# Sampled-softmax loss with log-uniform correction over gathered embedding rows

A Trainium2 kernel in raw Bass, and a series of changes to it. Each change is traced through the code, then its result is given.

For 2048 rows in 16 tiles of 128, the kernel computes the log-sum-exp of one true and 1024 sampled logits, less the true logit. GpSimd gathers table rows by indirect DMA; TensorE transposes the sampled and input rows (`turn_w`, `turn_x`) and multiplies, so that `score` leaves negated sampled logits in one of three two-bank PSUM slots. ScalarE copies and negates the transposed groups (`negate_x`) and takes exponentials with their sums in `exps`; VectorE makes the low parts (`lower_x`), most of the log counts' arithmetic, the true dot products (`dot`) and, in `top_logit`, adds the hit mask and takes the row minimum. Each `masks[:, t, :]` is made either by ScalarE as a `square` and a `hit` or by VectorE in `make_mask`, as `ACT_MASKS` decides. Counting semaphores order the engines, and `link` makes VectorE wait for its own instruction where the next one depends on it.

## The reference

~~~python
import numpy as np
import jax
import jax.numpy as jnp
def _softmax(x, axis=-1):
    return jax.nn.softmax(x, axis=axis)
def _gelu(x):
    return jax.nn.gelu(x, approximate=True)
def _silu(x):
    return jax.nn.silu(x)
def _sigmoid(x):
    return jax.nn.sigmoid(x)
def _layernorm(x, axis=-1, eps=1e-05):
    m = jnp.mean(x, axis=axis, keepdims=True)
    v = jnp.var(x, axis=axis, keepdims=True)
    return (x - m) / jnp.sqrt(v + eps)
def _scatter_add(tgt, idx, src, axis=0):
    return tgt.at[idx].add(src)
def _segment_sum(src, seg, n):
    return jax.ops.segment_sum(src, seg, n)
kernel_name = 'mk_rec_standalone_d1_rec_r8_748985'
def setup_inputs(seed: int=0):
    np.random.seed(seed)
    _w = jnp.asarray
    def _rec_inputs():
        import jax
        import jax.numpy as jnp
        _rk = jax.random.key(seed)
        r_movie_id = jax.random.randint(jax.random.fold_in(_rk, 1), (2048, 1), 145, 999883, jnp.int32)
        r_target_movie_id = jax.random.randint(jax.random.fold_in(_rk, 2), (2048, 1), 238, 999973, jnp.int32)
        return (r_movie_id, r_target_movie_id)
    r_movie_id, r_target_movie_id = _rec_inputs()
    def _L0_rec_setup():
        import jax, jax.numpy as jnp
        import numpy as np
        VOCAB = 125000
        EMBED = 64
        BATCH = 1024
        NUM_SAMPLED = 1024
        NEG_INF = -1000000000.0
        def _log_uniform_expected_count(ids, num_sampled, range_max):
            idsf = ids.astype(jnp.float32)
            p = (jnp.log(idsf + 2.0) - jnp.log(idsf + 1.0)) / jnp.log(float(range_max) + 1.0)
            return -jnp.expm1(num_sampled * jnp.log1p(-p))
        key = jax.random.key(seed)
        k1, k2, k3, k4, k5, k6 = jax.random.split(key, 6)
        movie_id = jax.random.randint(k1, (BATCH, 1), 0, VOCAB, dtype=jnp.int32)
        target_movie_id = jax.random.randint(k2, (BATCH, 1), 0, VOCAB, dtype=jnp.int32)
        sampled_ids = jax.random.randint(k3, (NUM_SAMPLED,), 0, VOCAB, dtype=jnp.int32)
        front_emb = jax.random.normal(k4, (VOCAB, EMBED), dtype=jnp.float32) * 0.05
        after_emb = jax.random.normal(k5, (VOCAB, EMBED), dtype=jnp.float32) * 0.05
        after_bias = jax.random.normal(k6, (VOCAB,), dtype=jnp.float32) * 0.05
        return {'movie_id': movie_id, 'target_movie_id': target_movie_id, 'sampled_ids': sampled_ids, 'front_emb': front_emb, 'after_emb': after_emb, 'after_bias': after_bias}
    _L0_rec_all = _L0_rec_setup()
    _L0_rec_in = {k: v for k, v in _L0_rec_all.items() if k in ('sampled_ids', 'front_emb', 'after_emb', 'after_bias')}
    del _L0_rec_all
    return {'r_movie_id': r_movie_id, 'r_target_movie_id': r_target_movie_id, 'L0_rec_sampled_ids': _L0_rec_in['sampled_ids'], 'L0_rec_front_emb': _L0_rec_in['front_emb'], 'L0_rec_after_emb': _L0_rec_in['after_emb'], 'L0_rec_after_bias': _L0_rec_in['after_bias']}
def reference(r_movie_id, r_target_movie_id, L0_rec_sampled_ids, L0_rec_front_emb, L0_rec_after_emb, L0_rec_after_bias):
    import jax
    import jax.numpy as jnp
    def _L0_rec_ref(movie_id, target_movie_id, sampled_ids, front_emb, after_emb, after_bias):
        import jax, jax.numpy as jnp
        import numpy as np
        VOCAB = 125000
        EMBED = 64
        BATCH = 1024
        NUM_SAMPLED = 1024
        NEG_INF = -1000000000.0
        def _log_uniform_expected_count(ids, num_sampled, range_max):
            idsf = ids.astype(jnp.float32)
            p = (jnp.log(idsf + 2.0) - jnp.log(idsf + 1.0)) / jnp.log(float(range_max) + 1.0)
            return -jnp.expm1(num_sampled * jnp.log1p(-p))
        inputs = front_emb[movie_id[:, 0]]
        labels = target_movie_id[:, 0]
        true_w = after_emb[labels]
        true_b = after_bias[labels]
        samp_w = after_emb[sampled_ids]
        samp_b = after_bias[sampled_ids]
        true_logits = jnp.sum(inputs * true_w, axis=-1) + true_b
        sampled_logits = jnp.einsum('bd,sd->bs', inputs, samp_w) + samp_b
        true_logits = true_logits - jnp.log(_log_uniform_expected_count(labels, NUM_SAMPLED, VOCAB))
        sampled_logits = sampled_logits - jnp.log(_log_uniform_expected_count(sampled_ids, NUM_SAMPLED, VOCAB))[None, :]
        hits = sampled_ids[None, :] == labels[:, None]
        sampled_logits = jnp.where(hits, sampled_logits + NEG_INF, sampled_logits)
        logits = jnp.concatenate([true_logits[:, None], sampled_logits], axis=1)
        loss = jax.nn.logsumexp(logits, axis=1) - logits[:, 0]
        return loss
    y = _L0_rec_ref(r_movie_id, r_target_movie_id, L0_rec_sampled_ids, L0_rec_front_emb, L0_rec_after_emb, L0_rec_after_bias)
    return y
_drawn_inputs = setup_inputs
def setup_inputs(seed=0):
    import zlib
    import numpy as np
    out = dict(_drawn_inputs(seed))
    spreads = {}
    factors = {'L0_rec_front_emb': 8.0, 'L0_rec_after_emb': 8.0, 'L0_rec_after_bias': 7.005}
    for name, (base, spread) in spreads.items():
        noise = np.random.default_rng([zlib.crc32(name.encode()), seed]).standard_normal(out[name].shape)
        drawn = base * np.exp(spread * noise) if base else spread * noise
        out[name] = jnp.asarray(drawn.astype(out[name].dtype))
    for name, factor in factors.items():
        out[name] = (out[name] * factor).astype(out[name].dtype)
    return out
~~~

## The kernel

This version passes the check below.

~~~python
import math
import numpy as np
import concourse.bass as bass
from concourse import mybir
from concourse.alu_op_type import AluOpType as ALU
from contextlib import ExitStack
P = 128
VOCAB = 125000
EMBED = 64
AUG = EMBED + 1
SAMPLES = 1024
BATCH = 2048
SAMPLE_TILES = SAMPLES // P
TILES = BATCH // P
NEG_INF = -1e9
SLOTS = 3
X_GROUPS = [(0, 1), (1, 2)] + [(t, t + 2) for t in range(2, TILES, 2)]
ACT_MASKS = (0, 2, 4, 6, 8, 10, 11, 13, 15)
QUARTERS = 4
GROUP = 4
BANK = 512
CORR = SAMPLE_TILES + TILES
SQRT_HALF = 0.70710677
LOG_P = (0.070376836, -0.1151461, 0.116769984)
LOG_Q = (-0.12420141, 0.14249323, -0.16668057)
LOG_R = (0.20000714, -0.24999994, 0.3333333)
LN2_LOW, LN2_HIGH = -0.00021219444, 0.6933594
def log_uniform_loss(nc, ids, sample_row, front, after, out):
    f32, i32 = mybir.dt.float32, mybir.dt.int32
    ACT = mybir.ActivationFunctionType
    AX = mybir.AxisListType
    ctx = ExitStack()
    with ctx:
        def sb(name, shape, dt=f32):
            return ctx.enter_context(nc.sbuf_tensor(name, shape, dt))
        def sem(name):
            return ctx.enter_context(nc.semaphore(name))
        LAB = SAMPLE_TILES
        MOV = SAMPLE_TILES + TILES
        COLS = MOV + TILES
        id_cols = sb("id_cols", [P, COLS], i32)
        wrap = sb("wrap", [P, COLS])
        wrapped = sb("wrapped", [P, COLS])
        rows = sb("rows", [P, COLS], i32)
        label = sb("label", [P, TILES])
        neg_label = sb("neg_label", [P, TILES])
        sample_ids = sb("sample_ids", [P, SAMPLES], i32)
        ident = sb("ident", [P, P])
        big = sb("big", [P, 1])
        ln_big = sb("ln_big", [P, 1])
        w_rows = sb("w_rows", [P, SAMPLE_TILES, AUG])
        x_rows = sb("x_rows", [P, TILES, AUG])
        t_rows = sb("t_rows", [P, TILES, AUG])
        f32r = mybir.dt.float32r
        wT_high = sb("wT_high", [P, SAMPLES], f32r)
        wT_low = sb("wT_low", [P, SAMPLES], f32r)
        xT = sb("xT", [P, BATCH // P * P], f32r)
        b_cols = sb("b_cols", [P, SAMPLE_TILES])
        b_split = sb("b_split", [P, SAMPLE_TILES, 2], f32r)
        b_parts = sb("b_parts", [P, SAMPLES], f32r)
        ones = sb("ones", [P, P], f32r)
        masks = sb("masks", [P, TILES, SAMPLES])
        prod = sb("prod", [P, TILES, AUG])
        x12 = sb("x12", [P, 2 * CORR])
        expo = sb("expo", [P, 2 * CORR], i32)
        mant_i = sb("mant_i", [P, 2 * CORR], i32)
        small = sb("small", [P, 2 * CORR])
        expf = sb("expf", [P, 2 * CORR])
        mk = sb("mk", [P, 2 * CORR])
        r = sb("r", [P, 2 * CORR])
        r2 = sb("r2", [P, 2 * CORR])
        r3 = sb("r3", [P, 2 * CORR])
        pa = sb("pa", [P, 2 * CORR])
        pq = sb("pq", [P, 2 * CORR])
        pr = sb("pr", [P, 2 * CORR])
        half = sb("half", [P, 2 * CORR])
        logs = sb("logs", [P, 2 * CORR])
        diff = sb("diff", [P, CORR])
        tt = sb("tt", [P, CORR])
        ser = sb("ser", [P, CORR])
        et = sb("et", [P, CORR])
        quot = sb("quot", [P, CORR])
        sel = sb("sel", [P, CORR], i32)
        neg_id = sb("neg_id", [P, CORR])
        log_count = sb("log_count", [P, CORR])
        row_max = sb("row_max", [P, 2, TILES])
        sums = sb("sums", [P, TILES])
        dots = sb("dots", [P, TILES])
        top = sb("top", [P, TILES])
        shifted = sb("shifted", [P, 2, TILES])
        weights = sb("weights", [P, 2, TILES])
        total = sb("total", [P, TILES])
        log_total = sb("log_total", [P, TILES])
        loss = sb("loss", [P, TILES])
        psum = ctx.enter_context(nc.psum_tensor("psum", [P, 8, BANK], f32))
        def logits(t):
            return psum[:, 2 * (t % SLOTS):2 * (t % SLOTS) + 2, :].rearrange("p a n -> p (a n)")
        def x_bank(g):
            return 2 * SLOTS + g % 2
        def x_arrived(g):
            return sum(16 * (b - a) for a, b in X_GROUPS[g % 2:g + 1:2])
        def x_cols(g):
            a, b = X_GROUPS[g]
            return slice(a * P, b * P)
        ids_in = sem("ids_in")
        row_in = sem("row_in")
        rows_ok = sem("rows_ok")
        consts_ok = sem("consts_ok")
        ident_step = sem("ident_step")
        ident_ok = sem("ident_ok")
        labels_ok = sem("labels_ok")
        w_in = [sem(f"w_in{q}") for q in range(QUARTERS)]
        x_in = [sem(f"x_in{k}") for k in range(2)]
        t_in = [sem(f"t_in{k}") for k in range(GROUP)]
        step = sem("step")
        t_ready = sem("t_ready")
        et_ok = sem("et_ok")
        quot_ok = sem("quot_ok")
        log_count_ok = sem("log_count_ok")
        w_turned = sem("w_turned")
        wT_high_ok = sem("wT_high_ok")
        wT_low_ok = sem("wT_low_ok")
        b_split_ok = sem("b_split_ok")
        b_turned = sem("b_turned")
        b_parts_ok = sem("b_parts_ok")
        x_high_ok = sem("x_high_ok")
        x_turned = sem("x_turned")
        xT_ok = sem("xT_ok")
        logits_ok = sem("logits_ok")
        act_mask = sem("act_mask")
        act_square = sem("act_square")
        dve_mask = sem("dve_mask")
        max_ok = sem("max_ok")
        exp_ok = sem("exp_ok")
        dot_ok = sem("dot_ok")
        shifted_ok = sem("shifted_ok")
        weights_ok = sem("weights_ok")
        total_ok = sem("total_ok")
        log_ok = sem("log_ok")
        loss_ok = sem("loss_ok")
        out_ok = sem("out_ok")
        on_act = lambda t: t in ACT_MASKS
        act_masks = [t for t in range(TILES) if on_act(t)]
        dve_masks = [t for t in range(TILES) if not on_act(t)]
        block = ctx.enter_context(nc.Block())
        @block.sync
        def _(sp):
            sp.dma_start(id_cols[:, :], ids).then_inc(ids_in, 16)
            sp.dma_start(sample_ids[:, :], sample_row.rearrange("(a n) -> a n", a=1).to_broadcast([P, SAMPLES])).then_inc(row_in, 16)
            sp.wait_ge(loss_ok, 1)
            sp.dma_start(out.rearrange("(p t) -> p t", t=TILES), loss[:, :]).then_inc(out_ok, 16)
            sp.wait_ge(out_ok, 16)
        @block.gpsimd
        def _(pool):
            pool.memset(ident[:, :], 0.0).then_inc(ident_step, 1)
            pool.memset(x_rows[:, :, EMBED], 1.0).then_inc(consts_ok, 1)
            pool.memset(ones[:, :].bitcast(f32), 1.0).then_inc(consts_ok, 1)
            pool.memset(b_parts[:, :].bitcast(f32), 0.0).then_inc(consts_ok, 1)
            pool.wait_ge(ident_step, 1)
            pool.affine_select(out=ident[:, :], in_=ident[:, :], compare_op=ALU.not_equal, fill=1.0,
                               base=0, pattern=[[-1, P]], channel_multiplier=1).then_inc(ident_ok, 1)
            def gather(dst, table, col):
                return pool.indirect_dma_start(dst, None, table,
                                               bass.IndirectOffsetOnAxis(ap=rows[:, col:col + 1], axis=0))
            def x_group(g):
                if g >= 2:
                    pool.wait_ge(x_in[g % 2], x_arrived(g - 2))
                for t in range(*X_GROUPS[g]):
                    gather(x_rows[:, t, 0:EMBED], front, MOV + t).then_inc(x_in[g % 2], 16)
            def true_row(t):
                g, k = divmod(t, GROUP)
                if g:
                    pool.wait_ge(t_in[k], 16 * g)
                gather(t_rows[:, t, :], after, LAB + t).then_inc(t_in[k], 16)
            pool.wait_ge(rows_ok, 1)
            for j in range(SAMPLE_TILES):
                gather(w_rows[:, j, :], after, j).then_inc(w_in[j // 2], 16)
            for g in range(len(X_GROUPS)):
                x_group(g)
            for t in range(TILES):
                true_row(t)
        @block.tensor
        def _(pe):
            pe.wait_ge(ident_ok, 1)
            pe.wait_ge(consts_ok, 3)
            def turn_x(g):
                pe.wait_ge(x_in[g % 2], x_arrived(g))
                if g >= 2:
                    pe.wait_ge(xT_ok, g - 1)
                for i, t in enumerate(range(*X_GROUPS[g])):
                    m = nc.tensor.transpose(psum[0:EMBED, x_bank(g), i * P:(i + 1) * P], x_rows[:, t, 0:EMBED],
                                            ident[:, :])
                m.then_inc(x_turned, 1)
            def turn_w(q):
                pe.wait_ge(w_in[q], 32)
                for i in range(2):
                    m = nc.tensor.transpose(psum[0:EMBED, q, i * P:(i + 1) * P], w_rows[:, 2 * q + i, 0:EMBED],
                                            ident[:, :])
                m.then_inc(w_turned, 1)
            def turn_b(h):
                for i in range(4):
                    m = nc.tensor.transpose(psum[0:2, 4 + h, i * P:(i + 1) * P],
                                            b_split[:, 4 * h + i, :].bitcast(f32), ident[:, :])
                m.then_inc(b_turned, 1)
            def warm(n):
                for _ in range(n):
                    nc.tensor.matmul(psum[:, 7, :], ones[:, :], ones[:, 0:1].to_broadcast([P, BANK]), start=True, stop=True)
            for q in range(QUARTERS):
                turn_w(q)
                warm((2, 4, 4, 0)[q])
            pe.wait_ge(b_split_ok, 1)
            turn_b(0)
            turn_b(1)
            warm(1)
            turn_x(0)
            turn_x(1)
            def score(t):
                if t >= SLOTS:
                    pe.wait_ge(exp_ok, t - SLOTS + 1)
                for h in range(2):
                    part = slice(h * BANK, (h + 1) * BANK)
                    o = psum[:, 2 * (t % SLOTS) + h, :]
                    x = xT[:, t * P:(t + 1) * P]
                    nc.tensor.matmul(o, x, wT_high[:, part], start=True, stop=False)
                    nc.tensor.matmul(o, x, wT_low[:, part], start=False, stop=False)
                    m = nc.tensor.matmul(o, ones[:, :], b_parts[:, part], start=False, stop=True)
                m.then_inc(logits_ok, 1)
            pe.wait_ge(wT_low_ok, QUARTERS)
            pe.wait_ge(b_parts_ok, 2)
            for t in range(TILES):
                for g, (a, b) in enumerate(X_GROUPS):
                    if a == t:
                        pe.wait_ge(xT_ok, g + 1)
                score(t)
                if t == 0:
                    turn_x(2)
                elif t % 2 == 0 and t < TILES - 2:
                    turn_x(t // 2 + 2)
        @block.scalar
        def _(act):
            nc.scalar.preload_act_table_set("natural_log_exp_and_others")
            made = [0]
            def square(t):
                nc.scalar.activation(masks[:, t, :], sample_ids[:, :], ACT.Square,
                                     bias=neg_label[:, t:t + 1], scale=1.0).then_inc(act_square, 1)
            def hit(t):
                made[0] += 1
                act.wait_ge(act_square, made[0])
                nc.scalar.activation(masks[:, t, :], masks[:, t, :], ACT.Exp, bias=ln_big[:, 0:1],
                                     scale=-256.0).then_inc(act_mask, 1)
            act.wait_ge(consts_ok, 3)
            act.wait_ge(row_in, 16)
            act.wait_ge(labels_ok, 1)
            def copy_w(q):
                act.wait_ge(w_turned, q + 1)
                c = slice(2 * q * P, (2 * q + 2) * P)
                nc.scalar.copy(wT_high[0:EMBED, c], psum[0:EMBED, q, 0:2 * P])
                nc.scalar.copy(wT_high[EMBED:, c], psum[0:EMBED, q, 0:2 * P]).then_inc(wT_high_ok, 1)
            def copy_b(h):
                act.wait_ge(b_turned, h + 1)
                nc.scalar.copy(b_parts[0:2, h * BANK:(h + 1) * BANK], psum[0:2, 4 + h, :]).then_inc(b_parts_ok, 1)
            def negate_x(g):
                act.wait_ge(x_turned, g + 1)
                n = x_cols(g).stop - x_cols(g).start
                nc.scalar.mul(xT[0:EMBED, x_cols(g)], psum[0:EMBED, x_bank(g), 0:n], -1.0).then_inc(x_high_ok, 1)
            square(0)
            hit(0)
            square(2)
            copy_w(0)
            hit(2)
            act.wait_ge(t_ready, 1)
            nc.scalar.activation(et[:, :], tt[:, :], ACT.Exp, scale=-1.0).then_inc(et_ok, 1)
            copy_w(1)
            square(4)
            copy_w(2)
            act.wait_ge(quot_ok, 1)
            nc.scalar.activation(log_count[:, :], quot[:, :], ACT.Ln).then_inc(log_count_ok, 1)
            hit(4)
            copy_w(3)
            copy_b(0)
            copy_b(1)
            negate_x(0)
            negate_x(1)
            square(6)
            hit(6)
            negate_x(2)
            square(8)
            todo = {1: 10, 2: 11, 4: 13, 5: 15}
            def exps(t):
                act.wait_ge(max_ok, t + 1)
                nc.scalar.activation(logits(t), logits(t), ACT.Exp, bias=row_max[:, 0, t:t + 1], scale=-1.0,
                                     accum_out=sums[:, t:t + 1]).then_inc(exp_ok, 1)
            for u in range(TILES // 2):
                exps(2 * u)
                if u + 2 < TILES // 2:
                    negate_x(u + 3)
                if u in todo:
                    square(todo[u])
                exps(2 * u + 1)
                if u == 0:
                    hit(8)
                if u in todo:
                    hit(todo[u])
            act.wait_ge(shifted_ok, 1)
            nc.scalar.activation(weights[:, :, :], shifted[:, :, :], ACT.Exp).then_inc(weights_ok, 1)
            act.wait_ge(total_ok, 1)
            nc.scalar.activation(log_total[:, :], total[:, :], ACT.Ln).then_inc(log_ok, 1)
        @block.vector
        def _(dve):
            done = [0]
            V = nc.vector
            def make_mask(t):
                V.scalar_tensor_tensor(masks[:, t, :], sample_ids[:, :], label[:, t:t + 1],
                                       big[:, 0:1].to_broadcast([P, SAMPLES]), ALU.is_equal,
                                       ALU.mult).then_inc(dve_mask, 1)
            def link(ins):
                done[0] += 1
                ins.then_inc(step, 1)
                dve.wait_ge(step, done[0])
            def lower_w(q):
                dve.wait_ge(wT_high_ok, q + 1)
                c = slice(2 * q * P, (2 * q + 2) * P)
                for half in (slice(0, EMBED), slice(EMBED, P)):
                    m = V.tensor_tensor(wT_low[half, c], psum[0:EMBED, q, 0:2 * P], wT_high[0:EMBED, c].bitcast(f32),
                                        ALU.subtract)
                m.then_inc(wT_low_ok, 1)
            def lower_x(g):
                dve.wait_ge(x_high_ok, g + 1)
                n = x_cols(g).stop - x_cols(g).start
                V.scalar_tensor_tensor(xT[EMBED:, x_cols(g)], psum[0:EMBED, x_bank(g), 0:n], -1.0,
                                       xT[0:EMBED, x_cols(g)].bitcast(f32), ALU.mult, ALU.subtract).then_inc(xT_ok, 1)
            dve.wait_ge(ids_in, 16)
            link(V.tensor_scalar(wrap[:, :], id_cols[:, :], 0.0, float(VOCAB), ALU.is_lt, ALU.mult))
            link(V.scalar_tensor_tensor(wrapped[:, :], id_cols[:, :], float(VOCAB - 1), wrap[:, :], ALU.min, ALU.add))
            V.tensor_scalar(rows[:, :], wrapped[:, :], 0.0, None, ALU.max).then_inc(rows_ok, 1)
            V.memset(big[:, :], -NEG_INF)
            V.memset(ln_big[:, :], math.log(-NEG_INF))
            V.tensor_scalar(label[:, :], id_cols[:, LAB:MOV], 1.0, None, ALU.mult)
            link(V.tensor_scalar(neg_label[:, :], id_cols[:, LAB:MOV], -1.0, None, ALU.mult))
            V.tensor_scalar(neg_id[:, :], id_cols[:, 0:CORR], 0.0, 3e38, ALU.min, ALU.mult).then_inc(labels_ok, 1)
            V.tensor_scalar(x12[:, 0:CORR], id_cols[:, 0:CORR], 1.0, None, ALU.add)
            link(V.tensor_scalar(x12[:, CORR:], id_cols[:, 0:CORR], 2.0, None, ALU.add))
            bits = x12[:, :].bitcast(i32)
            V.tensor_scalar(expo[:, :], bits, 23, None, ALU.logical_shift_right)
            link(V.tensor_scalar(mant_i[:, :], bits, 0x7fffff, 0x3f000000, ALU.bitwise_and, ALU.bitwise_or))
            m = mant_i[:, :].bitcast(f32)
            V.tensor_scalar(small[:, :], m, SQRT_HALF, None, ALU.is_lt)
            link(V.scalar_tensor_tensor(mk[:, :], m, SQRT_HALF, m, ALU.is_lt, ALU.mult))
            V.scalar_tensor_tensor(expf[:, :], expo[:, :], 126.0, small[:, :], ALU.subtract, ALU.subtract)
            link(V.scalar_tensor_tensor(r[:, :], m, 1.0, mk[:, :], ALU.subtract, ALU.add))
            V.tensor_scalar(pa[:, :], r[:, :], LOG_P[0], LOG_P[1], ALU.mult, ALU.add)
            V.tensor_scalar(pq[:, :], r[:, :], LOG_Q[0], LOG_Q[1], ALU.mult, ALU.add)
            V.tensor_scalar(pr[:, :], r[:, :], LOG_R[0], LOG_R[1], ALU.mult, ALU.add)
            link(V.tensor_tensor(r2[:, :], r[:, :], r[:, :], ALU.mult))
            V.tensor_tensor(pa[:, :], pa[:, :], r[:, :], ALU.mult)
            V.tensor_tensor(pq[:, :], pq[:, :], r[:, :], ALU.mult)
            V.tensor_tensor(pr[:, :], pr[:, :], r[:, :], ALU.mult)
            V.scalar_tensor_tensor(half[:, :], r2[:, :], -0.5, r[:, :], ALU.mult, ALU.add)
            link(V.tensor_tensor(r3[:, :], r2[:, :], r[:, :], ALU.mult))
            link(V.scalar_tensor_tensor(pa[:, :], pa[:, :], LOG_P[2], r3[:, :], ALU.add, ALU.mult))
            link(V.scalar_tensor_tensor(pa[:, :], pq[:, :], LOG_Q[2], pa[:, :], ALU.add, ALU.add))
            link(V.tensor_tensor(pa[:, :], pa[:, :], r3[:, :], ALU.mult))
            link(V.scalar_tensor_tensor(pa[:, :], pr[:, :], LOG_R[2], pa[:, :], ALU.add, ALU.add))
            link(V.tensor_tensor(pa[:, :], pa[:, :], r3[:, :], ALU.mult))
            link(V.scalar_tensor_tensor(pa[:, :], expf[:, :], LN2_LOW, pa[:, :], ALU.mult, ALU.add))
            link(V.tensor_tensor(half[:, :], half[:, :], pa[:, :], ALU.add))
            link(V.scalar_tensor_tensor(logs[:, :], expf[:, :], LN2_HIGH, half[:, :], ALU.mult, ALU.add))
            link(V.tensor_tensor(diff[:, :], logs[:, CORR:], logs[:, 0:CORR], ALU.subtract))
            log_range = math.log(VOCAB + 1.0)
            c = [SAMPLES / (n * log_range ** n) for n in range(1, 6)]
            link(V.tensor_scalar(tt[:, :], diff[:, :], c[4], c[3], ALU.mult, ALU.add))
            link(V.tensor_tensor(tt[:, :], tt[:, :], diff[:, :], ALU.mult))
            for n in (2, 1, 0):
                link(V.scalar_tensor_tensor(tt[:, :], tt[:, :], c[n], diff[:, :], ALU.add, ALU.mult))
            e = [(-1.0) ** n / math.factorial(n + 1) for n in range(7)]
            V.tensor_scalar(sel[:, :], tt[:, :], 0.5, None, ALU.is_lt).then_inc(t_ready, 1)
            link(V.tensor_scalar(ser[:, :], tt[:, :], e[6], e[5], ALU.mult, ALU.add))
            link(V.tensor_tensor(ser[:, :], ser[:, :], tt[:, :], ALU.mult))
            for n in (4, 3, 2, 1, 0):
                link(V.scalar_tensor_tensor(ser[:, :], ser[:, :], e[n], tt[:, :], ALU.add, ALU.mult))
            dve.wait_ge(et_ok, 1)
            link(V.tensor_scalar(quot[:, :], et[:, :], -1.0, 1.0, ALU.mult, ALU.add))
            link(V.copy_predicated(quot[:, :], sel[:, :], ser[:, :]))
            V.tensor_tensor(quot[:, :], quot[:, :], neg_id[:, :], ALU.add).then_inc(quot_ok, 1)
            def split_b():
                for q in range(QUARTERS):
                    dve.wait_ge(w_in[q], 32)
                dve.wait_ge(log_count_ok, 1)
                link(V.tensor_tensor(b_cols[:, :], log_count[:, 0:SAMPLE_TILES], w_rows[:, :, EMBED], ALU.subtract))
                link(V.tensor_copy(b_split[:, :, 0], b_cols[:, :]))
                V.tensor_tensor(b_split[:, :, 1], b_cols[:, :], b_split[:, :, 0].bitcast(f32), ALU.subtract).then_inc(b_split_ok, 1)
            lower_w(0)
            lower_w(1)
            split_b()
            lower_w(2)
            lower_w(3)
            dve.wait_ge(row_in, 16)
            lower_x(0)
            lower_x(1)
            make_mask(dve_masks[0])
            def top_logit(t):
                dve.wait_ge(logits_ok, t + 1)
                if on_act(t):
                    dve.wait_ge(act_mask, act_masks.index(t) + 1)
                else:
                    dve.wait_ge(dve_mask, dve_masks.index(t) + 1)
                V.tensor_tensor_reduce(out=logits(t), in0=logits(t), in1=masks[:, t, :],
                                       scale=1.0, scalar=3e38, op0=ALU.add, op1=ALU.min,
                                       accum_out=row_max[:, 0, t:t + 1]).then_inc(max_ok, 1)
            def dot(t):
                g, k = divmod(t, GROUP)
                dve.wait_ge(x_in[(t // 2 + 1) % 2], x_arrived(t // 2 + 1))
                dve.wait_ge(t_in[k], 16 * (g + 1))
                V.tensor_tensor_reduce(out=prod[:, t, :], in0=x_rows[:, t, :], in1=t_rows[:, t, :],
                                       scale=1.0, scalar=0.0, op0=ALU.mult, op1=ALU.add,
                                       accum_out=dots[:, t:t + 1]).then_inc(dot_ok, 1)
            dots_at = {8: 1, 9: 2, 10: 2, 11: 2, 12: 2, 13: 2, 14: 2, 15: 3}
            dots_done = 0
            dve.wait_ge(consts_ok, 3)
            for t in range(TILES):
                top_logit(t)
                if t % 2 and t // 2 + 2 < TILES // 2:
                    lower_x(t // 2 + 3)
                if t == 0:
                    lower_x(2)
                if t % 2 == 0 and t // 2 + 1 < len(dve_masks):
                    make_mask(dve_masks[t // 2 + 1])
                for _ in range(dots_at.get(t, 0)):
                    dot(dots_done)
                    dots_done += 1
            dve.wait_ge(dot_ok, TILES)
            link(V.tensor_tensor(row_max[:, 1, :], log_count[:, SAMPLE_TILES:], dots[:, :], ALU.subtract))
            link(V.tensor_tensor(top[:, :], row_max[:, 0, :], row_max[:, 1, :], ALU.min))
            V.tensor_tensor(shifted[:, 0, :], top[:, :], row_max[:, 0, :], ALU.subtract)
            V.tensor_tensor(shifted[:, 1, :], top[:, :], row_max[:, 1, :], ALU.subtract).then_inc(shifted_ok, 1)
            dve.wait_ge(weights_ok, 1)
            dve.wait_ge(exp_ok, TILES)
            link(V.tensor_tensor(total[:, :], sums[:, :], weights[:, 0, :], ALU.mult))
            V.tensor_tensor(total[:, :], total[:, :], weights[:, 1, :], ALU.add).then_inc(total_ok, 1)
            dve.wait_ge(log_ok, 1)
            V.tensor_tensor(loss[:, :], log_total[:, :], shifted[:, 1, :], ALU.subtract).then_inc(loss_ok, 1)
def kernel(**inputs):
    import concourse.bacc as bacc
    from concourse.bass_utils import run_bass_kernel_spmd as run
    nc = bacc.Bacc("TRN2", target_bir_lowering=False, num_devices=1)
    got = {k: np.asarray(v) for k, v in inputs.items()}
    sampled = got["L0_rec_sampled_ids"]
    arrays = {
        "ids": np.concatenate([sampled.reshape(SAMPLE_TILES, P).T, got["r_target_movie_id"].reshape(P, TILES),
                               got["r_movie_id"].reshape(P, TILES)], axis=1),
        "sample_row": sampled,
        "front": got["L0_rec_front_emb"],
        "after": np.concatenate([got["L0_rec_after_emb"], got["L0_rec_after_bias"].reshape(VOCAB, 1)], axis=1),
    }
    arrays = {k: np.ascontiguousarray(a) for k, a in arrays.items()}
    args = [nc.dram_tensor(k, a.shape, mybir.dt.from_np(a.dtype), kind="ExternalInput").ap()
            for k, a in arrays.items()]
    out = nc.dram_tensor("out", (BATCH,), mybir.dt.float32, kind="ExternalOutput").ap()
    log_uniform_loss(nc, *args, out)
    return run(nc, [arrays], core_ids=[0]).results[0]["out"]
~~~

## The check

Each version is built for the chip and then run in the instruction-level simulator with its race detector on. The run must end, and the outputs must be finite and agree with the reference within bounds. A version can fail by a data race (a PSUM bank conflict among them), a semaphore race, a deadlock, NaN or inf, wrong values, a read of memory that it has not written, or a refusal by the build. The simulator fills memory that was never written with NaN and refuses most reads of bytes that still belong to an earlier tile.

## Change 1, to the kernel above

~~~diff
--- before.py
+++ after.py
@@ -15,7 +15,7 @@
 NEG_INF = -1e9
 SLOTS = 3
 X_GROUPS = [(0, 1), (1, 2)] + [(t, t + 2) for t in range(2, TILES, 2)]
-ACT_MASKS = (0, 2, 4, 6, 8, 10, 11, 13, 15)
+ACT_MASKS = (0, 2, 4, 6, 8, 10, 12, 14, 15)
 QUARTERS = 4
 GROUP = 4
 BANK = 512
@@ -228,14 +228,14 @@
             pe.wait_ge(wT_low_ok, QUARTERS)
             pe.wait_ge(b_parts_ok, 2)
             for t in range(TILES):
+                if t % 2 == 0 and 2 <= t < TILES - 2:
+                    turn_x(t // 2 + 2)
                 for g, (a, b) in enumerate(X_GROUPS):
                     if a == t:
                         pe.wait_ge(xT_ok, g + 1)
                 score(t)
                 if t == 0:
                     turn_x(2)
-                elif t % 2 == 0 and t < TILES - 2:
-                    turn_x(t // 2 + 2)
         @block.scalar
         def _(act):
             nc.scalar.preload_act_table_set("natural_log_exp_and_others")
@@ -285,7 +285,8 @@
             hit(6)
             negate_x(2)
             square(8)
-            todo = {1: 10, 2: 11, 4: 13, 5: 15}
+            between = {0: (hit, 8), 1: (square, 10), 2: (hit, 10), 3: (square, 12), 4: (hit, 12), 5: (hit, 14), 6: (hit, 15)}
+            behind = {4: (square, 14), 5: (square, 15)}
             def exps(t):
                 act.wait_ge(max_ok, t + 1)
                 nc.scalar.activation(logits(t), logits(t), ACT.Exp, bias=row_max[:, 0, t:t + 1], scale=-1.0,
@@ -294,13 +295,13 @@
                 exps(2 * u)
                 if u + 2 < TILES // 2:
                     negate_x(u + 3)
-                if u in todo:
-                    square(todo[u])
+                if u in between:
+                    make, t = between[u]
+                    make(t)
                 exps(2 * u + 1)
-                if u == 0:
-                    hit(8)
-                if u in todo:
-                    hit(todo[u])
+                if u in behind:
+                    make, t = behind[u]
+                    make(t)
             act.wait_ge(shifted_ok, 1)
             nc.scalar.activation(weights[:, :, :], shifted[:, :, :], ACT.Exp).then_inc(weights_ok, 1)
             act.wait_ge(total_ok, 1)
@@ -395,9 +396,10 @@
             lower_w(2)
             lower_w(3)
             dve.wait_ge(row_in, 16)
+            make_mask(dve_masks[0])
             lower_x(0)
             lower_x(1)
-            make_mask(dve_masks[0])
+            make_mask(dve_masks[1])
             def top_logit(t):
                 dve.wait_ge(logits_ok, t + 1)
                 if on_act(t):
@@ -414,7 +416,7 @@
                 V.tensor_tensor_reduce(out=prod[:, t, :], in0=x_rows[:, t, :], in1=t_rows[:, t, :],
                                        scale=1.0, scalar=0.0, op0=ALU.mult, op1=ALU.add,
                                        accum_out=dots[:, t:t + 1]).then_inc(dot_ok, 1)
-            dots_at = {8: 1, 9: 2, 10: 2, 11: 2, 12: 2, 13: 2, 14: 2, 15: 3}
+            dots_at = {8: 1, 9: 2, 10: 2, 11: 2, 12: 2, 13: 2, 14: 2, 15: 2}
             dots_done = 0
             dve.wait_ge(consts_ok, 3)
             for t in range(TILES):
@@ -423,8 +425,8 @@
                     lower_x(t // 2 + 3)
                 if t == 0:
                     lower_x(2)
-                if t % 2 == 0 and t // 2 + 1 < len(dve_masks):
-                    make_mask(dve_masks[t // 2 + 1])
+                if t % 2 == 0 and t // 2 + 2 < len(dve_masks):
+                    make_mask(dve_masks[t // 2 + 2])
                 for _ in range(dots_at.get(t, 0)):
                     dot(dots_done)
                     dots_done += 1
~~~

The change gives masks 12 and 14 to ScalarE and 11 and 13 to VectorE, respaces `square` and `hit`, moves later `turn_x` calls ahead of `score`, makes VectorE masks one step earlier, and edits `dots_at`. Two things are to be checked: whether each `turn_x` can meet its `xT_ok` wait before the `score` behind it, and whether the `dot` calls raise `dot_ok` to `TILES`.

`turn_x(g)` waits for `xT_ok` at `g - 1`, and for g = 3 to 8 it now stands ahead of `score(2g - 4)`. For g = 3 the increments come from `lower_x(0)` and `lower_x(1)` before the VectorE loop; for g = 4 the last is `lower_x(2)` behind `top_logit(0)`. For g >= 5 it is `lower_x(g - 2)` behind `top_logit(2g - 9)`, which needs `negate_x(g - 2)` behind `exps(2g - 10)`, and `turn_x(g - 2)`. All of these concern tiles scored before t = 2g - 4, so the wait is met.

`dots_at` now gives one `dot` at t = 8 and two at each of the seven values 9 to 15: 1 + 14 = 15 calls. Each raises `dot_ok` by 1, and `dve.wait_ge(dot_ok, TILES)` asks for 16.

VectorE stops at that wait. The increment of `shifted_ok` lies behind it, so ScalarE waits for `shifted_ok` before `weights`. The increment of `loss_ok` lies further behind, so the output DMA's queue waits too. None of the three can move: a deadlock.

Verdict: it deadlocks.

Result: the version deadlocked.

~~~text
DeadlockException: Deadlock detected!
simulate(): machine quiescent with 11 timeline(s) still parked — deadlock:
  Core 0: DVE is stuck at I-731 (TensorTensor, kernel.py:434): dot_ok (Sem137) is 15 and must be >= 16. Everything found on this core that adds to it has run; DVE I-791 (ISA, kernel.py:416) is the last in program order.
  Core 0: SP is stuck at I-55 (DMACopy, kernel.py:151): loss_ok (Sem142) is 0 and must be >= 1. DVE I-743 (TensorTensor, kernel.py:443) would add 1, but comes 7 instructions after I-731, where DVE is stuck.
  Core 0: ACT is stuck at I-499 (Activation, kernel.py:306): shifted_ok (Sem138) is 0 and must be >= 1. DVE I-736 (TensorTensor, kernel.py:437) would add 1, but comes 3 instructions after I-731, where DVE is stuck.
[cut]
~~~

## Change 2, to the kernel above

~~~diff
--- before.py
+++ after.py
@@ -15,7 +15,7 @@
 NEG_INF = -1e9
 SLOTS = 3
 X_GROUPS = [(0, 1), (1, 2)] + [(t, t + 2) for t in range(2, TILES, 2)]
-ACT_MASKS = (0, 2, 4, 6, 8, 10, 11, 13, 15)
+ACT_MASKS = (0, 2, 4, 6, 8, 10, 12, 13, 15)
 QUARTERS = 4
 GROUP = 4
 BANK = 512
~~~

The change replaces 11 by 12 in `ACT_MASKS`, from which `act_masks` and `dve_masks` are built, and leaves the rest of the kernel as it was. Two things are to be checked: whether the tiles listed in `todo` and in `dve_masks` together write every `masks[:, t, :]` exactly once, and whether each count `top_logit` awaits on `act_mask` or `dve_mask` stands for tile `t`'s own mask.

`todo` makes ScalarE square and hit tiles 10, 11, 13 and 15, after 0, 2, 4, 6 and 8. `dve_masks` is now [1, 3, 5, 7, 9, 11, 14], and `make_mask` is called for exactly those. Tile 11 is written by both engines and tile 12 by neither. The double write is ordered: `lower_x(6)` at t = 7 waits for `negate_x(6)`, which stands behind `hit(11)` on ScalarE's queue, strict FIFO by the Trainium skill's page on PSUM, and VectorE makes mask 11 only after `top_logit(8)`.

In `act_masks` tile 12 has index 6, so `top_logit(12)` waits for `act_mask` at 7. The hits run 0, 2, 4, 6, 8, 10, 11, so the seventh increment is that of `hit(11)`. The wait is satisfied by another tile's mask.

`top_logit(12)` then takes `in1=masks[:, t, :]` with t = 12, and those 1024 columns hold nothing that the kernel wrote. The simulator refuses the read. On a chip, leftover bytes would be added to the logits.

Verdict: it reads memory that it has not written, or goes out of bounds.

Result: the version read memory that it had not written, or went out of bounds.

~~~text
RuntimeError: Attempt to read data for sbuf tensor masks (id: 26) accessed memory that's uninitialized
~~~

## Change 3, to the kernel above

~~~diff
--- before.py
+++ after.py
@@ -15,7 +15,7 @@
 NEG_INF = -1e9
 SLOTS = 3
 X_GROUPS = [(0, 1), (1, 2)] + [(t, t + 2) for t in range(2, TILES, 2)]
-ACT_MASKS = (0, 2, 4, 6, 8, 10, 11, 13, 15)
+ACT_MASKS = (0, 2, 4, 6, 8, 10, 12, 14)
 QUARTERS = 4
 GROUP = 4
 BANK = 512
@@ -285,7 +285,7 @@
             hit(6)
             negate_x(2)
             square(8)
-            todo = {1: 10, 2: 11, 4: 13, 5: 15}
+            todo = {1: 10, 2: 12, 4: 14}
             def exps(t):
                 act.wait_ge(max_ok, t + 1)
                 nc.scalar.activation(logits(t), logits(t), ACT.Exp, bias=row_max[:, 0, t:t + 1], scale=-1.0,
@@ -395,9 +395,10 @@
             lower_w(2)
             lower_w(3)
             dve.wait_ge(row_in, 16)
+            make_mask(dve_masks[0])
             lower_x(0)
             lower_x(1)
-            make_mask(dve_masks[0])
+            make_mask(dve_masks[1])
             def top_logit(t):
                 dve.wait_ge(logits_ok, t + 1)
                 if on_act(t):
@@ -414,22 +415,27 @@
                 V.tensor_tensor_reduce(out=prod[:, t, :], in0=x_rows[:, t, :], in1=t_rows[:, t, :],
                                        scale=1.0, scalar=0.0, op0=ALU.mult, op1=ALU.add,
                                        accum_out=dots[:, t:t + 1]).then_inc(dot_ok, 1)
-            dots_at = {8: 1, 9: 2, 10: 2, 11: 2, 12: 2, 13: 2, 14: 2, 15: 3}
+            dots_at = {8: 1, 9: 2, 10: 2, 11: 2, 12: 2, 13: 2, 14: 1}
             dots_done = 0
             dve.wait_ge(consts_ok, 3)
             for t in range(TILES):
+                if t == TILES - 1:
+                    while dots_done < TILES:
+                        dot(dots_done)
+                        dots_done += 1
+                    dve.wait_ge(dot_ok, TILES)
+                    link(V.tensor_tensor(row_max[:, 1, :], log_count[:, SAMPLE_TILES:], dots[:, :], ALU.subtract))
                 top_logit(t)
                 if t % 2 and t // 2 + 2 < TILES // 2:
                     lower_x(t // 2 + 3)
                 if t == 0:
                     lower_x(2)
-                if t % 2 == 0 and t // 2 + 1 < len(dve_masks):
-                    make_mask(dve_masks[t // 2 + 1])
+                if t % 2 == 0 and t // 2 + 2 < len(dve_masks):
+                    make_mask(dve_masks[t // 2 + 2])
                 for _ in range(dots_at.get(t, 0)):
                     dot(dots_done)
                     dots_done += 1
-            dve.wait_ge(dot_ok, TILES)
-            link(V.tensor_tensor(row_max[:, 1, :], log_count[:, SAMPLE_TILES:], dots[:, :], ALU.subtract))
+            dve.wait_ge(max_ok, TILES)
             link(V.tensor_tensor(top[:, :], row_max[:, 0, :], row_max[:, 1, :], ALU.min))
             V.tensor_tensor(shifted[:, 0, :], top[:, :], row_max[:, 0, :], ALU.subtract)
             V.tensor_tensor(shifted[:, 1, :], top[:, :], row_max[:, 1, :], ALU.subtract).then_inc(shifted_ok, 1)
~~~

The change gives even masks to ScalarE and odd ones to VectorE, makes VectorE masks earlier, and moves the remaining dots and the `row_max[:, 1, :]` subtraction ahead of the last `top_logit`. Two things are to be checked: whether all `TILES` dots are issued before the `dot_ok` wait, and whether the `max_ok` wait orders the last write of `row_max[:, 0, :]` before `top` is computed.

`dots_at` sums to 1 + 5 x 2 + 1 = 12 by the end of t = 14. At t = 15 the `while` loop issues dots 12 to 15, so 16 calls, each raising `dot_ok` by 1, stand ahead of `dve.wait_ge(dot_ok, TILES)`. They wait only for gathers: `dot(15)` needs `t_in[3]` at 64, from four `true_row` calls, and `x_in[0]` at 144, from nine gathered tiles. The subtraction therefore reads complete `dots`, and `link` waits for it.

`top_logit` writes column t of `row_max[:, 0, :]` through `accum_out` and raises `max_ok` by 1 in each of 16 trips. `dve.wait_ge(max_ok, TILES)` needs all 16, the last from `top_logit(15)` itself, so column 15 is written before `top` reads it.

The masks agree with the new split. ScalarE squares and hits 0, 2, 4, 6, 8, 10, 12, 14 in that order. VectorE makes 1 and 3 before its loop, and 5, 7, 9, 11, 13, 15 at t = 0, 2, 4, 6, 8, 10, each ahead of its `top_logit`.

Verdict: it passes the check.

Result: the version passed the check.

## Change 4, on top of change 3

~~~diff
--- before.py
+++ after.py
@@ -435,7 +435,8 @@
                 for _ in range(dots_at.get(t, 0)):
                     dot(dots_done)
                     dots_done += 1
-            dve.wait_ge(max_ok, TILES)
+            dve.wait_ge(dot_ok, TILES)
+            link(V.tensor_tensor(row_max[:, 1, :], log_count[:, SAMPLE_TILES:], dots[:, :], ALU.subtract))
             link(V.tensor_tensor(top[:, :], row_max[:, 0, :], row_max[:, 1, :], ALU.min))
             V.tensor_tensor(shifted[:, 0, :], top[:, :], row_max[:, 0, :], ALU.subtract)
             V.tensor_tensor(shifted[:, 1, :], top[:, :], row_max[:, 1, :], ALU.subtract).then_inc(shifted_ok, 1)
~~~

The change replaces the `max_ok` wait after the loop with a `dot_ok` wait and a second, linked computation of `row_max[:, 1, :]`. Two things are to be checked: whether the last `top_logit`'s write of `row_max[:, 0, :]` is complete when `top` reads it, and whether the second write of `row_max[:, 1, :]` is ordered after the first and before its readers.

`top_logit(15)` writes the last column of `row_max[:, 0, :]`; behind it on VectorE come the new linked subtraction and then `top`. `link` gives the subtraction an increment of `step` and makes VectorE wait for it. The `dot_ok` wait passes at once, since 16 was already required ahead of `top_logit(15)`. The Trainium skill's VectorE page states that a semaphore or one intervening Vector instruction removes a stale same-engine read. Here an instruction behind `top_logit(15)` must finish before `top` is issued, so column 15 is in place.

The first write of `row_max[:, 1, :]` is also linked, at t = 15 ahead of `top_logit(15)`, so it has completed before the second is issued. Both subtract `dots` from the same columns of `log_count`. `dots_at` has no entry for 15, so no `dot` runs between them and the values agree.

The second `link` ends before `top` and `shifted[:, 1, :]` read the result. ScalarE's `exps` reads `row_max[:, 0, t:t + 1]`, which neither write touches.

Verdict: it passes the check.

Result: the version passed the check.

## Change 5, to the kernel above

~~~diff
--- before.py
+++ after.py
@@ -15,7 +15,7 @@
 NEG_INF = -1e9
 SLOTS = 3
 X_GROUPS = [(0, 1), (1, 2)] + [(t, t + 2) for t in range(2, TILES, 2)]
-ACT_MASKS = (0, 2, 4, 6, 8, 10, 11, 13, 15)
+ACT_MASKS = (0, 2, 4, 6, 8, 10, 12, 14, 15)
 QUARTERS = 4
 GROUP = 4
 BANK = 512
@@ -228,14 +228,14 @@
             pe.wait_ge(wT_low_ok, QUARTERS)
             pe.wait_ge(b_parts_ok, 2)
             for t in range(TILES):
+                if t % 2 == 0 and 2 <= t < TILES - 2:
+                    turn_x(t // 2 + 2)
                 for g, (a, b) in enumerate(X_GROUPS):
                     if a == t:
                         pe.wait_ge(xT_ok, g + 1)
                 score(t)
                 if t == 0:
                     turn_x(2)
-                elif t % 2 == 0 and t < TILES - 2:
-                    turn_x(t // 2 + 2)
         @block.scalar
         def _(act):
             nc.scalar.preload_act_table_set("natural_log_exp_and_others")
@@ -285,7 +285,8 @@
             hit(6)
             negate_x(2)
             square(8)
-            todo = {1: 10, 2: 11, 4: 13, 5: 15}
+            between = {0: (hit, 8), 1: (square, 10), 2: (hit, 10), 3: (square, 12), 4: (hit, 12), 5: (hit, 14), 6: (hit, 15)}
+            behind = {4: (square, 14), 5: (square, 15)}
             def exps(t):
                 act.wait_ge(max_ok, t + 1)
                 nc.scalar.activation(logits(t), logits(t), ACT.Exp, bias=row_max[:, 0, t:t + 1], scale=-1.0,
@@ -294,13 +295,13 @@
                 exps(2 * u)
                 if u + 2 < TILES // 2:
                     negate_x(u + 3)
-                if u in todo:
-                    square(todo[u])
+                if u in between:
+                    make, t = between[u]
+                    make(t)
                 exps(2 * u + 1)
-                if u == 0:
-                    hit(8)
-                if u in todo:
-                    hit(todo[u])
+                if u in behind:
+                    make, t = behind[u]
+                    make(t)
             act.wait_ge(shifted_ok, 1)
             nc.scalar.activation(weights[:, :, :], shifted[:, :, :], ACT.Exp).then_inc(weights_ok, 1)
             act.wait_ge(total_ok, 1)
@@ -395,9 +396,10 @@
             lower_w(2)
             lower_w(3)
             dve.wait_ge(row_in, 16)
+            make_mask(dve_masks[0])
             lower_x(0)
             lower_x(1)
-            make_mask(dve_masks[0])
+            make_mask(dve_masks[1])
             def top_logit(t):
                 dve.wait_ge(logits_ok, t + 1)
                 if on_act(t):
@@ -414,7 +416,7 @@
                 V.tensor_tensor_reduce(out=prod[:, t, :], in0=x_rows[:, t, :], in1=t_rows[:, t, :],
                                        scale=1.0, scalar=0.0, op0=ALU.mult, op1=ALU.add,
                                        accum_out=dots[:, t:t + 1]).then_inc(dot_ok, 1)
-            dots_at = {8: 1, 9: 2, 10: 2, 11: 2, 12: 2, 13: 2, 14: 2, 15: 3}
+            dots_at = {8: 1, 9: 2, 10: 2, 11: 2, 12: 2, 13: 2, 14: 4, 15: 1}
             dots_done = 0
             dve.wait_ge(consts_ok, 3)
             for t in range(TILES):
@@ -423,8 +425,8 @@
                     lower_x(t // 2 + 3)
                 if t == 0:
                     lower_x(2)
-                if t % 2 == 0 and t // 2 + 1 < len(dve_masks):
-                    make_mask(dve_masks[t // 2 + 1])
+                if t % 2 == 0 and t // 2 + 2 < len(dve_masks):
+                    make_mask(dve_masks[t // 2 + 2])
                 for _ in range(dots_at.get(t, 0)):
                     dot(dots_done)
                     dots_done += 1
~~~

The change gives masks 12 and 14 to ScalarE and 11 and 13 to VectorE, respaces `square` and `hit`, moves later `turn_x` calls ahead of `score`, makes VectorE masks earlier, and shifts two dots to tile 14. Two things are to be checked: whether each moved `turn_x` can meet its `xT_ok` wait without a cycle, and whether `dots_at` issues exactly `TILES` dots.

TensorE's order is now `score(0)`, `turn_x(2)`, `score(1)`, `turn_x(3)`, `score(2)`, and so on to `turn_x(8)` ahead of `score(12)`. The wait for `xT_ok` at `g - 1` needs `lower_x(g - 2)`: before the VectorE loop for g = 3, behind `top_logit(0)` for g = 4, behind `top_logit(2g - 9)` from g = 5. For g = 8 that is `lower_x(6)` behind `top_logit(7)`, fed by `negate_x(6)` behind `exps(6)` and by `turn_x(6)` at t = 8, while the waiting call is at t = 12. Every link leads to an earlier tile, so no cycle forms. The same wait frees bank `x_bank(g)` of its readers.

`dots_at` gives 1 + 5 x 2 + 4 + 1 = 16 calls of `dot`, so `dot_ok` reaches `TILES`.

The masks match too. ScalarE squares and hits 0, 2, 4, 6, 8, 10, 12, 14, 15 in that order, with `hit(15)` behind `exps(12)`. VectorE makes 1 and 3 before its loop and 5, 7, 9, 11, 13 at t = 0, 2, 4, 6, 8.

Verdict: it passes the check.

Result: the version passed the check.

## Change 6, on top of change 5

~~~diff
--- before.py
+++ after.py
@@ -15,7 +15,7 @@
 NEG_INF = -1e9
 SLOTS = 3
 X_GROUPS = [(0, 1), (1, 2)] + [(t, t + 2) for t in range(2, TILES, 2)]
-ACT_MASKS = (0, 2, 4, 6, 8, 10, 12, 14, 15)
+ACT_MASKS = (0, 2, 4, 6, 8, 10, 12, 13, 15)
 QUARTERS = 4
 GROUP = 4
 BANK = 512
@@ -285,8 +285,8 @@
             hit(6)
             negate_x(2)
             square(8)
-            between = {0: (hit, 8), 1: (square, 10), 2: (hit, 10), 3: (square, 12), 4: (hit, 12), 5: (hit, 14), 6: (hit, 15)}
-            behind = {4: (square, 14), 5: (square, 15)}
+            between = {0: (hit, 8), 1: (hit, 10), 2: (square, 12), 3: (hit, 12), 4: (square, 13), 5: (hit, 13), 6: (hit, 15)}
+            behind = {0: (square, 10), 5: (square, 15)}
             def exps(t):
                 act.wait_ge(max_ok, t + 1)
                 nc.scalar.activation(logits(t), logits(t), ACT.Exp, bias=row_max[:, 0, t:t + 1], scale=-1.0,
~~~

The change gives mask 13 to ScalarE and mask 14 to VectorE, and rewrites `between` and `behind` to place the `square` and `hit` calls accordingly. Two things are to be checked: whether every `hit` follows its own `square` in the order that `act_square` counts, and whether each `hit(t)` precedes any `exps` that depends on `top_logit(t)`, with `act_mask` counting in `act_masks` order.

Before its loop ScalarE issues `square` and `hit` for 0, 2, 4 and 6, then `square(8)`. The loop adds `hit(8)` and `square(10)` at u = 0, `hit(10)` at 1, `square(12)` at 2, `hit(12)` at 3, `square(13)` at 4, `hit(13)` and then `square(15)` at 5, and `hit(15)` at 6. Both sequences run 0, 2, 4, 6, 8, 10, 12, 13, 15. The n-th `hit` waits for `act_square` at n, and the n-th `square` is its own and is issued ahead of it.

`act_masks` is that same list, so `act_masks.index(t) + 1` counts up to tile t's own hit: 7 for 12, 8 for 13, 9 for 15. `hit(12)` stands behind `exps(6)`, `hit(13)` behind `exps(10)`, `hit(15)` behind `exps(12)`. Each `exps` ahead of a hit waits for the `top_logit` of a lower tile, so no hit waits on itself.

`dve_masks` is [1, 3, 5, 7, 9, 11, 14]. VectorE makes 11 at t = 6 and 14 at t = 8, both before use.

Verdict: it passes the check.

Result: the version passed the check.

## Change 7, on top of change 5

~~~diff
--- before.py
+++ after.py
@@ -228,8 +228,6 @@
             pe.wait_ge(wT_low_ok, QUARTERS)
             pe.wait_ge(b_parts_ok, 2)
             for t in range(TILES):
-                if t % 2 == 0 and 2 <= t < TILES - 2:
-                    turn_x(t // 2 + 2)
                 for g, (a, b) in enumerate(X_GROUPS):
                     if a == t:
                         pe.wait_ge(xT_ok, g + 1)
@@ -396,10 +394,9 @@
             lower_w(2)
             lower_w(3)
             dve.wait_ge(row_in, 16)
-            make_mask(dve_masks[0])
             lower_x(0)
             lower_x(1)
-            make_mask(dve_masks[1])
+            make_mask(dve_masks[0])
             def top_logit(t):
                 dve.wait_ge(logits_ok, t + 1)
                 if on_act(t):
@@ -416,7 +413,7 @@
                 V.tensor_tensor_reduce(out=prod[:, t, :], in0=x_rows[:, t, :], in1=t_rows[:, t, :],
                                        scale=1.0, scalar=0.0, op0=ALU.mult, op1=ALU.add,
                                        accum_out=dots[:, t:t + 1]).then_inc(dot_ok, 1)
-            dots_at = {8: 1, 9: 2, 10: 2, 11: 2, 12: 2, 13: 2, 14: 4, 15: 1}
+            dots_at = {8: 1, 9: 2, 10: 2, 11: 2, 12: 2, 13: 2, 14: 2, 15: 3}
             dots_done = 0
             dve.wait_ge(consts_ok, 3)
             for t in range(TILES):
@@ -425,8 +422,8 @@
                     lower_x(t // 2 + 3)
                 if t == 0:
                     lower_x(2)
-                if t % 2 == 0 and t // 2 + 2 < len(dve_masks):
-                    make_mask(dve_masks[t // 2 + 2])
+                if t % 2 == 0 and t // 2 + 1 < len(dve_masks):
+                    make_mask(dve_masks[t // 2 + 1])
                 for _ in range(dots_at.get(t, 0)):
                     dot(dots_done)
                     dots_done += 1
~~~

The change deletes the `turn_x` call ahead of `score` in the TensorE loop, makes VectorE masks one step later, and moves two dots from tile 14 to tile 15. Two things are to be checked: whether `make_mask` still reaches every tile in `dve_masks` before its `top_logit`, and whether the remaining `turn_x` calls raise `x_turned` to every count that `negate_x` awaits.

`dve_masks` is [1, 3, 5, 7, 9, 11, 13]. VectorE makes 1 before its loop, and `make_mask(dve_masks[t // 2 + 1])` makes 3, 5, 7, 9, 11, 13 at t = 0, 2, 4, 6, 8, 10. Each precedes its `top_logit`. The dots come to 1 + 6 x 2 + 3 = 16. Neither falls short.

TensorE now calls `turn_x(0)` and `turn_x(1)` before its loop and `turn_x(2)` at t = 0, so `x_turned` ends at 3. ScalarE calls `negate_x(0)`, `negate_x(1)` and `negate_x(2)` before its loop; at u = 0, behind `exps(0)`, it calls `negate_x(3)`, which waits for 4.

ScalarE stops there with `x_high_ok` at 3. VectorE passes `top_logit(1)` and stops in `lower_x(3)`, which waits for `x_high_ok` at 4, so `xT_ok` stays at 3. TensorE issues scores 0 to 3, the last allowed by `exps(0)`, and at t = 4 waits for `xT_ok` at 4. All three engines are parked, and the transpose ScalarE waits for is not in TensorE's program.

Verdict: it deadlocks.

Result: the version deadlocked.

~~~text
DeadlockException: Deadlock detected!
simulate(): machine quiescent with 18 timeline(s) still parked — deadlock:
  Core 0: ACT is stuck at I-419 (Activation, kernel.py:263): x_turned (Sem129) is 3 and must be >= 4. Everything found on this core that adds to it has run; PE I-259 (Matmult, kernel.py:191) is the last in program order.
  Core 0: PL is stuck at I-737 (EventSemaphore, just after kernel.py:163): barrier_Pool_Activation_PE_DVE_SP_gather (Sem96) is 0 and must be >= 4. ACT I-728 (Drain, just after kernel
~~~

## Change 8, on top of change 6

~~~diff
--- before.py
+++ after.py
@@ -285,8 +285,8 @@
             hit(6)
             negate_x(2)
             square(8)
-            between = {0: (hit, 8), 1: (hit, 10), 2: (square, 12), 3: (hit, 12), 4: (square, 13), 5: (hit, 13), 6: (hit, 15)}
-            behind = {0: (square, 10), 5: (square, 15)}
+            between = {0: (hit, 8), 1: (hit, 10), 2: (square, 12), 3: (square, 13), 4: (hit, 13), 5: (square, 15), 6: (hit, 15)}
+            behind = {0: (square, 10), 2: (hit, 12)}
             def exps(t):
                 act.wait_ge(max_ok, t + 1)
                 nc.scalar.activation(logits(t), logits(t), ACT.Exp, bias=row_max[:, 0, t:t + 1], scale=-1.0,
@@ -430,8 +430,7 @@
                 for _ in range(dots_at.get(t, 0)):
                     dot(dots_done)
                     dots_done += 1
-            dve.wait_ge(dot_ok, TILES)
-            link(V.tensor_tensor(row_max[:, 1, :], log_count[:, SAMPLE_TILES:], dots[:, :], ALU.subtract))
+            dve.wait_ge(max_ok, TILES)
             link(V.tensor_tensor(top[:, :], row_max[:, 0, :], row_max[:, 1, :], ALU.min))
             V.tensor_tensor(shifted[:, 0, :], top[:, :], row_max[:, 0, :], ALU.subtract)
             V.tensor_tensor(shifted[:, 1, :], top[:, :], row_max[:, 1, :], ALU.subtract).then_inc(shifted_ok, 1)
~~~

The change respaces the `square` and `hit` calls in `between` and `behind`, and replaces the `dot_ok` wait and the `row_max[:, 1, :]` subtraction after the loop with a `max_ok` wait. Two things are to be checked: whether each `hit` follows its own `square` and keeps the order of `act_masks`, and whether `row_max[:, 1, :]` is written before `top` and `shifted` read it.

The hits run 8 at u = 0, 10 at 1, 12 at 2, 13 at 4 and 15 at 6, after 0, 2, 4 and 6 before the loop: the order of `act_masks`. The squares run 10 at u = 0, 12 at 2 ahead of `hit(12)`, 13 at 3 and 15 at 5, so the n-th `hit` finds its own square counted in `act_square`. The mask schedule holds.

`row_max` has two halves. `top_logit` writes `accum_out=row_max[:, 0, t:t + 1]`, 16 columns of the first half. The second half was written after the loop by the linked subtraction of `dots` from `log_count[:, SAMPLE_TILES:]`, and the diff takes that line out. `dve.wait_ge(max_ok, TILES)` is reached after 16 `top_logit` calls and vouches for the first half alone.

The next instruction computes `top` from `row_max[:, 0, :]` and `row_max[:, 1, :]`. Its second input is 16 columns that the kernel has not written, and the simulator refuses the read. On a chip, leftover bytes would enter `top`, `shifted` and the loss.

Verdict: it reads memory that it has not written, or goes out of bounds.

Result: the version read memory that it had not written, or went out of bounds.

~~~text
RuntimeError: Attempt to read data for sbuf tensor row_max (id: 50) accessed memory that's uninitialized
~~~
